# Perceiver block: cross-attention, selective-scan mixer and top-8 routed experts

A Trainium2 kernel in raw Bass, and a series of changes to it. Each change is traced through the code, then its result is given.

The kernel runs a mixer phase, an expert phase and a combine phase. In the mixer, `G` walks over attention strips, 16 slots to each of 16 pairs of batches, while the mixer work of earlier pairs is spread over the same slots. Small tensor-engine products share three PSUM banks in `ring`: `JOBS` lists every use in order, `NUMBER` picks the bank, and `FREED` counts the jobs that each evacuating engine has to free. The tensor engine's `take` waits until the job three places earlier has been freed, and the evacuating engine waits on `ring_full` before it reads the bank. Other semaphores such as `exp_done`, `max_done`, `pv_done`, `dve_q` and `routed` order strips, links within one engine's chains and the scatter of routed rows.

## The inputs

The reference program's inputs, by name, type and shape:

~~~text
x: float32 [32, 64, 256]
ctx_2048: float32 [32, 1601, 256]
L0_xattn_wq: float32 [256, 256]
L0_xattn_bq: float32 [256]
L0_xattn_wkv: float32 [512, 256]
L0_xattn_bkv: float32 [512]
L0_xattn_wp: float32 [256, 256]
L0_xattn_bp: float32 [256]
L0_attn_x_proj_w: float32 [160, 256]
L0_attn_dt_proj_w: float32 [256, 128]
L0_attn_dt_proj_b: float32 [256]
L0_attn_A_log: float32 [256, 16]
L0_attn_D_param: float32 [256]
L0_ffn_gate_w: float32 [64, 256]
L0_ffn_w_gate: float32 [64, 96, 256]
L0_ffn_w_up: float32 [64, 96, 256]
L0_ffn_w_down: float32 [64, 256, 96]
~~~

## The kernel

This version passes the check below. Parts that the changes do not touch are left out, as marked.

~~~python
from contextlib import ExitStack
import numpy as np
import concourse.bass as bass
from concourse import mybir
F32 = mybir.dt.float32
F32R = mybir.dt.float32r
BF16 = mybir.dt.bfloat16
U32 = mybir.dt.uint32
ALU = mybir.AluOpType
ACT = mybir.ActivationFunctionType
AX = mybir.AxisListType
P = 128
B, N, D = 32, 64, 256
M = 1601
H, DH = 16, 16
DT = D // P
TOK = B * N
PAIRS = TOK // P
HG = 8
STRIPS = 4
KT = (M + P - 1) // P
NS, R = 16, 128
E, TOPK, FF = 64, 8, 96
CAP = 2 * TOK * TOPK // E
CT = CAP // P
MAGIC = 12582912.0
EPS = 1e-5
STEPS = 4
SLOTS = STEPS * STRIPS
V_UNITS = [[2 * u, 2 * u + 1] for u in range(KT // 2 - 1)] + [[KT - 1], [KT - 3, KT - 2]]
BANKS = 3
WIDTHS = [4, 3, 3, 3]
NO_VALUES = ()
ALL_STRIPS = PAIRS * SLOTS
CLEARS = 2 * SLOTS
Y_CLEARS = 16
XW = D + 2 * TOPK
NO_PLACE = TOK * TOPK
QUADS = 4
CK = 2 * ((M + 2 * QUADS - 1) // (2 * QUADS))
MC = QUADS * CK
CK_LAST = M - (QUADS - 1) * CK
LOWEST = -3.0e38
LAG = 4
LEAD = 6
OF = 4
BATCHES = B
PART_AT = {1: (1, 0), 2: (1, 1), 3: (1, 2), 4: (1, 3), 7: (2, 0), 8: (2, 1), 10: (2, 2), 11: (2, 3)}
LOAD_AT = {2: (2, 0), 3: (2, 1), 4: (2, 2), 5: (2, 3), 8: (3, 0), 9: (3, 1), 11: (3, 2), 12: (3, 3)}
END = SLOTS * (PAIRS + 1) + LAG
LAST = PAIRS - 1
MIX = {(4, 0): ["O3"], (5, 0): ["oqT"], (5, 1): ["proj"], (6, 0): ["ln2T"], (6, 1): ["xp"], (6, 2): ["dt"],
       (8, 2): ["XQ"], (9, 2): ["Q"], (10, 2): ["O0"], (14, 2): ["O1"], (1, 0): ["yT"], (1, 2): ["O2"],
       (2, 0): ["ln3T"], (2, 1): ["logits"], (3, 2): ["pos"]}
QS = NS // 4
UNITS = 2 * NS // QS
FIRST_DECAY = 4
SUMMED_LATE = ()
def mixer_at(G):
    i, slot = divmod(G, SLOTS)
    p, m = (i - 1, slot - LAG) if slot >= LAG else (i - 2, slot - LAG + SLOTS)
    return (p, m) if 0 <= p < PAIRS else (None, m)
def group(n, k):
    first = sum(WIDTHS[(n + 1 + j) % STRIPS] for j in range(k))
    return range(first, first + WIDTHS[(n + 1 + k) % STRIPS])
def in_flight(G):
    return [(G - 1 - k, k) for k in range(STRIPS) if 0 <= G - 1 - k < ALL_STRIPS]
def values_at(G):
    i, slot = divmod(G, SLOTS)
    if 2 <= slot <= 8 and i < PAIRS:
        return i, 1, slot - 2
    if slot >= 10 and i + 1 < PAIRS:
        return i + 1, 0, slot - 10
    if slot == 0 and 0 < i < PAIRS:
        return i, 0, len(V_UNITS) - 1
    return None
def small_at(G, place):
    i, slot = divmod(G, SLOTS)
    p = mixer_at(G)[0]
    jobs = []
    names = MIX.get((slot, place), [])
    if i == PAIRS and slot in (3, 4) and place == 0:
        names = ["O3"] if slot == 3 else []
    for name in names:
        if name in ("O0", "O1", "O2", "O3"):
            n = (i if name in ("O0", "O1") else i - 1) * STEPS + int(name[1])
            if 0 <= n < PAIRS * STEPS:
                jobs.append(("O", n))
        elif name in ("XQ", "Q"):
            if i + 1 < PAIRS:
                jobs.append((name, i + 1))
        elif p is not None:
            jobs.append((name, p))
    return jobs
def jobs_at(G):
    turns = [("T", G, k) for k in range(STRIPS)] if 0 < G <= ALL_STRIPS else []
    v = [("V",) + values_at(G)] if values_at(G) else []
    keys = [("K", G + LEAD)] if G + LEAD < ALL_STRIPS else []
    if G % SLOTS in NO_VALUES:
        return turns + small_at(G, 0) + keys + small_at(G, 1)
    return turns[:2] + small_at(G, 0) + v + turns[2:] + small_at(G, 1) + keys + small_at(G, 2)
def freed_by(job):
    return "act" if job[0] in ("T", "K") or job[0] == "V" and job[2] == 1 else "dve"
START = [("K", 0), ("K", 1), ("XQ", 0), ("K", 2), ("Q", 0), ("K", 3), ("K", 4), ("K", 5)]
JOBS = (START + [("V", 0, 0, unit) for unit in range(len(V_UNITS))]
        + [job for G in range(END) for job in jobs_at(G)])
NUMBER = {job: n for n, job in enumerate(JOBS)}
FREED = {}
for by in ("act", "dve"):
    FREED.update({job: n + 1 for n, job in enumerate(j for j in JOBS if freed_by(j) == by)})
def full_at(*job):
    return NUMBER[job] + 1
def free_at(*job):
    return FREED[job]
def bank_of(*job):
    return NUMBER[job] % BANKS
def held_by(*job):
    return JOBS[NUMBER[job] - BANKS] if NUMBER[job] >= BANKS else None
def part_at(G, at):
    i, slot = divmod(G, SLOTS)
    if slot not in at:
        return None
    ahead, c = at[slot]
    return (2 * i + ahead, c) if 2 * i + ahead < BATCHES else None
def multiplied_at(n, t):
    return next(n + 1 + k for k in range(STRIPS) if t in group(n, k))
UNIT_NAMES = [f"{u // 4}{u % 4}" for u in range(8)]
DVE_ORDER = (["OQ", "X2", "V2", "LN2", "Z", "EZ", "U"] + ["S" + u for u in UNIT_NAMES] + ["V3", "LN3", "LOGITS", "SEL"])
ACT_ORDER = ["EXPZ", "LNZ"] + ["AB" + u for u in UNIT_NAMES] + ["PROBS"]
POOL_ORDER = ["R2"] + ["BX" + u for u in UNIT_NAMES] + ["R3"]
Q_LINKS = 9
B_LINKS, ROUTE_LINKS = 58, 9
def in_order(order):
    def at(i, name):
        return i * len(order) + order.index(name) + 1
    return at
dve_at, act_at, pool_at = (in_order(o) for o in (DVE_ORDER, ACT_ORDER, POOL_ORDER))
def keys_in(t):
    return min(P, MC - t * P)
def after(eng, sem, value):
    if isinstance(value, int) and value <= 0:
        return
    eng.wait_ge(sem, value)
class Chain:
    def __init__(self, eng, sem, turn, per, pause=None):
        self.eng, self.sem, self.base, self.per, self.n, self.pause = eng, sem, turn * per, per, 0, pause
# ... lines 147 to 155 left out
    def end(self):
        assert self.n == self.per, self.n
def mixer_phase(nc, io, dram):
    with ExitStack() as ctx:
        def sb(name, shape, dt=F32):
            return ctx.enter_context(nc.sbuf_tensor("sb_" + name, shape, dt))
        def sem(name):
            return ctx.enter_context(nc.semaphore(name))
# ... lines 164 to 177 left out
        A = sb("A", [P, DT, NS])
# ... lines 179 to 186 left out
        K = [sb(f"K{n}", [P, CK]) for n in range(OF)]
        V = [sb(f"V{n}", [P, KT, D]) for n in range(2)]
        q_f = sb("q_f", [P, 2, DT, N])
        q_own = sb("q_own", [P, STEPS, 2, N])
        Q = [sb(f"Q{n}", [P, STRIPS, 2, 2, N]) for n in range(2)]
# ... lines 192 to 196 left out
        OT = [sb(f"OT{n}", [P, P]) for n in range(2)]
# ... lines 198 to 209 left out
        BCT = sb("BCT", [2 * NS, P])
        BC = sb("BC", [P, 2 * NS, P])
# ... lines 212 to 239 left out
        S = ctx.enter_context(nc.psum_tensor("S", [P, 2048], F32))
        ring = [ctx.enter_context(nc.psum_tensor(f"W{n}", [P, 512], F32)) for n in range(BANKS)]
        O = ctx.enter_context(nc.psum_tensor("O", [P, 512], F32))
# ... lines 243 to 303 left out
        DTB, DP = range(2)
        scores_of = S[:].rearrange("p (c k) -> p c k", c=QUADS)[:, :, 0:CK]
        def step_of(n):
            j, s = divmod(n % SLOTS, STRIPS)
            return divmod(j, DT) + (s,)
        @block.sync
        def _(sp):
# ... lines 311 to 350 left out
            for G in range(END):
# ... lines 352 to 364 left out
                if slot == 0 and nxt:
                    sp.wait_ge(ring_full, full_at("XQ", i))
                    sp.dma_start(x_q[:], x_rows(i + 1)).then_inc(x_in, 16)
                if slot == 3 and 1 <= i <= PAIRS:
# ... lines 369 to 372 left out
                if m == 2 and p is not None:
                    sp.wait_ge(ring_free["dve"], free_at("xp", p))
                    sp.dma_start(dram["bc"], BCT[:]).then_inc(bc_out, 16)
                    sp.wait_ge(bc_out, 16 * (p + 1))
# ... lines 377 to 386 left out
        def _(pool):
# ... lines 388 to 390 left out
            pool.memset(ones[:], 1.0).then_inc(consts, 1)
            pool.memset(neg_half[:], -0.5).then_inc(consts, 1)
            pool.iota(iota_e[:], [[1, E]], base=0, channel_multiplier=0,
                      allow_small_or_imprecise_dtypes=True).then_inc(consts, 1)
# ... lines 395 to 409 left out
            def rstd_q(i):
                pool.wait_ge(var_up, i + 1)
                pool.tensor_tensor(st[:, 1:2], st[:, 0:1], neg_half[:], ALU.pow).then_inc(rstd_up, 1)
            def part_q(i):
                pool.wait_ge(q_f_up, i + 1)
                for half in range(2):
                    after(pool, q_in[half], 16 * QUADS * i)
                of_heads = (q_f[:].rearrange("p b g n -> p (b g) n").unsqueeze(2).to_broadcast([P, STEPS, 2, N]),
                            headmask[:].unsqueeze(1).unsqueeze(3).to_broadcast([P, STEPS, 2, N]))
                pool.tensor_tensor(q_own[:], *of_heads, ALU.mult).then_inc(q_up, 1)
            def scan_input(p, unit):
                h, q = divmod(unit, NS // QS)
                if unit == 0:
                    pool.wait_ge(dve_up, dve_at(p, "U"))
                    pool.wait_ge(b_in, (p + 1) * 16)
                if h == 1:
                    pool.wait_ge(dve_y, p * UNITS + q + 1)
                mine = slice(q * QS, (q + 1) * QS)
                pool.tensor_tensor(bx[:, mine, :], u[:, h, :].unsqueeze(1).to_broadcast([P, QS, P]), BC[:, mine, :],
                                   ALU.mult).then_inc(pool_up, 1)
            def scatter(p):
                if p == 0:
                    pool.wait_ge(xe_clear, 16 * CLEARS)
                pool.wait_ge(routed, p + 1)
                pool.tensor_tensor(pause_p[:], neg_half[:], neg_half[:], ALU.add).then_inc(idx_seen, 1)
                pool.wait_ge(idx_seen, p + 1)
                for t in range(TOPK):
                    pool.indirect_dma_start(
                        dram["xe"], bass.IndirectOffsetOnAxis(ap=sc_idx[:, t:t + 1], axis=0),
                        row3[:], None, bounds_check=E * CAP - 1, oob_is_err=False).then_inc(scattered, 16)
            rstd_q(0)
            part_q(0)
            for i in range(PAIRS + 2):
                ended, prev, nxt = i >= 2, 1 <= i <= PAIRS, i + 1 < PAIRS
                if ended:
                    pool.wait_ge(dve_up, dve_at(i - 2, "V3"))
                    pool.tensor_tensor(st[:, 17:18], st[:, 16:17], neg_half[:], ALU.pow).then_inc(pool_up, 1 if i - 2 < LAST else 1 + UNITS)
                if nxt:
                    rstd_q(i + 1)
                if prev:
                    pool.wait_ge(dve_up, dve_at(i - 1, "V2"))
                    pool.tensor_tensor(st[:, 9:10], st[:, 8:9], neg_half[:], ALU.pow).then_inc(pool_up, 1)
                if ended:
                    scatter(i - 2)
                if prev and i < PAIRS:
                    for unit in range(UNITS // 2):
                        scan_input(i - 1, unit)
                if nxt:
                    part_q(i + 1)
                if prev and i < PAIRS:
                    for unit in range(UNITS // 2, UNITS):
                        scan_input(i - 1, unit)
            pool.wait_ge(scattered, 16 * TOPK * PAIRS)
        @block.tensor
        def _(pe):
            def take(*job):
                had = held_by(*job)
                if had is not None:
                    pe.wait_ge(ring_free[freed_by(had)], free_at(*had))
                return ring[bank_of(*job)]
            pe.wait_ge(consts, 11)
# ... lines 471 to 477 left out
            def turn_x(pair):
                W = take("XQ", pair)
# ... lines 480 to 483 left out
            def q_mm(pair):
                W = take("Q", pair)
                pe.wait_ge(ring_free["dve"], free_at("XQ", pair))
                for g in range(DT):
                    for k in range(DT):
# ... lines 489 to 491 left out
            def k_mm(n):
                batch, g, c = n // (2 * QUADS), n // QUADS % DT, n % QUADS
                W = take("K", n)
# ... lines 495 to 502 left out
            def v_mm(pair, b, unit):
                W = take("V", pair, b, unit)
                last = min(MC, (V_UNITS[unit][-1] + 1) * P) - 1
                pe.wait_ge(ctx_lo_up, (2 * pair + b) * QUADS + last // CK + 1)
                products = [(x, w, k) for x, w in ((ctx_hi, wkv_hi), (ctx_hi, wkv_lo), (ctx_lo, wkv_hi)) for k in range(DT)]
                for n, t in enumerate(V_UNITS[unit]):
# ... lines 509 to 512 left out
            def scores(n):
                half, g, s = step_of(n)
                if s == 0 and g == 0:
                    pe.wait_ge(q_in[half], 16 * QUADS * (n // SLOTS + 1))
                pe.wait_ge(k_in[n % OF], 16 * QUADS * (n // OF + 1))
                after(pe, exp_done, n)
# ... lines 519 to 524 left out
            def turn(G, k):
                n = G - 1
                W = take("T", G, k)
                if k == 0:
                    pe.wait_ge(exp_done, n + 1)
                for at, t in enumerate(group(n, k)):
                    ins = pe.transpose(W[0:keys_in(t), at * P:(at + 1) * P],
                                       probs[n % 2][:, t * P:t * P + keys_in(t)], ident[:])
                ins.then_inc(ring_full, 1)
            def times_v(G):
                strips = in_flight(G)
                if G <= ALL_STRIPS:
                    pe.wait_ge(ring_free["act"], free_at("T", G, 0))
                    if (G - 1) % (2 * STRIPS) == 0:
                        last = ("V", (G - 1) // SLOTS, step_of(G - 1)[0], len(V_UNITS) - 1)
                        pe.wait_ge(ring_free[freed_by(last)], free_at(*last))
                    after(pe, ot_up, G - STRIPS)
                else:
                    pe.wait_ge(ring_free["act"], free_at("T", ALL_STRIPS, STRIPS - 1))
                for at in range(WIDTHS[G % STRIPS]):
                    for n, k in strips:
                        b, g, s = step_of(n)
                        t = group(n, k)[at]
                        ins = pe.matmul(O[32 * s:32 * s + 32, 0:P],
                                        V[b][0:keys_in(t), t, g * P + 32 * s:g * P + 32 * s + 32],
                                        probsT[k][n % (k + 1)][0:keys_in(t), at * P:(at + 1) * P],
                                        start=(t == 0), stop=(t == KT - 1))
                ins.then_inc(pv_done, 1)
            def turn_o(step):
                W = take("O", step)
                pe.wait_ge(ot_up, (step + 1) * STRIPS)
                pe.transpose(W[:, 0:P], OT[step % 2][:], ident[:]).then_inc(ring_full, 1)
            def turn_two(p, name, src, ready, value):
                W = take(name, p)
# ... lines 559 to 562 left out
            def rest(name, p):
                if name == "oqT":
                    turn_two(p, "oqT", lambda k: oq[:, k * P:(k + 1) * P], dve_up, dve_at(p, "OQ"))
                if name == "proj":
                    W = take("proj", p)
                    pe.wait_ge(ring_free["dve"], free_at("oqT", p))
                    for k in range(DT):
                        ins = pe.matmul(W[:, 0:D], oqT[:, k, :], wpT[:, k, :], start=(k == 0), stop=(k == DT - 1))
# ... lines 571 to 573 left out
                if name == "xp":
                    W = take("xp", p)
                    pe.wait_ge(ring_free["dve"], free_at("ln2T", p))
                    for k in range(DT):
                        pe.matmul(W[:, 0:P], xpT[:, k, 0:R], ln2T[:, k, :], start=(k == 0), stop=(k == DT - 1))
# ... lines 579 to 582 left out
                if name == "dt":
                    W = take("dt", p)
                    pe.wait_ge(ring_free["dve"], free_at("xp", p))
                    for h in range(DT):
                        ins = pe.matmul(W[:, h * P:(h + 1) * P], dpT[:, h * P:(h + 1) * P], dlT[:], start=True, stop=True)
# ... lines 588 to 592 left out
                if name == "logits":
                    W = take("logits", p)
                    pe.wait_ge(ring_free["dve"], free_at("ln3T", p))
                    for k in range(DT):
                        ins = pe.matmul(W[:, 0:E], ln3T[:, k, :], gateT[:, k, :], start=(k == 0), stop=(k == DT - 1))
                    ins.then_inc(ring_full, 1)
                if name == "pos":
                    W = take("pos", p)
# ... lines 601 to 603 left out
            def last_sums(unit):
# ... lines 605 to 607 left out
                W = ring[bank_of("yT", LAST)]
                pe.wait_ge(dve_y, LAST * UNITS + unit + 1)
                if q == 0:
                    pe.matmul(W[:, h * P:(h + 1) * P], y[:, h, :], ident[:], start=True, stop=False)
# ... lines 612 to 617 left out
            turn_w(wq_rows, S, 1)
            pe.wait_ge(kv_in, 16 * len(kv_loads))
            for name, n in START:
                if name == "K":
# ... lines 622 to 629 left out
            turn_w(wp_rows, O, 3)
            pe.wait_ge(w_in, 16 * len(loads))
            pe.wait_ge(wq_set, 4)
            def small(G, place):
# ... lines 634 to 675 left out
        def _(act):
            act.preload_act_table_set("natural_log_exp_and_others")
            def part_ctx(batch, c):
                act.wait_ge(ctx_in[c], 16 * (batch + 1))
                if batch > 0:
                    act.wait_ge(ring_full, full_at("K", (batch - 1) * 2 * QUADS + QUADS + c))
                own = slice(c * CK, (c + 1) * CK)
                act.activation(ctx_hi[:, :, own], ctx_t[:, :, own], ACT.Copy).then_inc(ctx_hi_up, 1)
            def k_up(n):
                four, c = divmod(n, QUADS)
                g = four % DT
                act.wait_ge(ring_full, full_at("K", n))
                if c == 0 and four >= 2:
                    for half in range(OF):
# ... lines 690 to 692 left out
            def turned(G, k):
                n = G - 1
                act.wait_ge(ring_full, full_at("T", G, k))
                after(act, pv_done, G - 1)
                wide = len(group(n, k)) * P
                act.activation(probsT[k][n % (k + 1)][:, 0:wide], ring[bank_of("T", G, k)][:, 0:wide], ACT.Copy)\
                   .then_inc(ring_free["act"], 1)
            def soft(n):
                act.wait_ge(max_done, n + 1)
                if n > 1:
                    act.wait_ge(ring_full, full_at("T", n - 1, STRIPS - 1))
                slot = n % SLOTS
                act.activation(probs[n % 2][:].rearrange("p (c k) -> p c k", c=QUADS), scores_of, ACT.Exp, bias=negmax[:, slot:slot + 1],
                               accum_out=den[:, slot:slot + 1]).then_inc(exp_done, 1)
            def v_up(pair, b, unit):
                tiles = V_UNITS[unit]
                act.wait_ge(ring_full, full_at("V", pair, b, unit))
                if pair > 0:
                    last = (pair - 1) * SLOTS + (b + 1) * 2 * STRIPS
                    act.wait_ge(pv_done, max(multiplied_at(n, t) for n in range(last - STRIPS, last) for t in tiles))
                act.activation(V[b][0:keys_in(tiles[-1]), tiles[0]:tiles[-1] + 1, :].rearrange("p t d -> p (t d)"),
                                ring[bank_of("V", pair, b, unit)][0:keys_in(tiles[-1]), 0:len(tiles) * D], ACT.Copy).then_inc(ring_free["act"], 1)
            def ot_up_(n):
                s = n % STRIPS
                act.wait_ge(pv_done, n + STRIPS)
                if s == 0 and n >= 2 * STRIPS:
                    act.wait_ge(ring_full, full_at("O", n // STRIPS - 2))
                act.activation(OT[n // STRIPS % 2][32 * s:32 * s + 32, :], O[32 * s:32 * s + 32, 0:P], ACT.Copy).then_inc(ot_up, 1)
            def decay(p, unit, part):
                h, q = divmod(unit, NS // QS)
                if part == 0:
                    act.wait_ge(dve_up, dve_at(p, "U" if h == 0 else "S" + UNIT_NAMES[unit - 4]))
                for n in range(part * QS // 2, (part + 1) * QS // 2):
                    ins = act.activation(abar[q][:, n, :], dt_[:, h, :], ACT.Exp, scale=A[:, h, q * QS + n:q * QS + n + 1])
                if part == 1:
                    ins.then_inc(act_up, 1)
            act.wait_ge(kv_in, 16 * len(kv_loads))
            act.activation(wkv_hi[:], wkv_in[:], ACT.Copy).then_inc(wkv_hi_up, 1)
            for c in range(QUADS):
                part_ctx(0, c)
            for n in range(LEAD):
                k_up(n)
            act.wait_ge(w_in, 16 * len(loads))
            act.activation(A[:], A[:], ACT.Exp).then_inc(a_set, 1)
            act.wait_ge(a_set, 1)
            act.mul(A[:], A[:], -1.0).then_inc(a_set, 1)
            act.wait_ge(a_set, 2)
            for G in range(END):
# ... lines 741 to 753 left out
                    turned(G, 2)
                scanned = p is not None and 0 <= m - FIRST_DECAY < UNITS
                if scanned:
                    decay(p, m - FIRST_DECAY, 0)
                if G < ALL_STRIPS:
                    soft(G)
                if m == 3 and p is not None:
                    act.wait_ge(dve_up, dve_at(p, "Z"))
                    act.activation(ez, negz, ACT.Exp).then_inc(act_up, 1)
                if values_at(G) and values_at(G)[1] == 1:
                    v_up(*values_at(G))
                if strip and G % SLOTS not in NO_VALUES:
                    turned(G, 2)
                if m == 3 and p is not None:
                    act.wait_ge(dve_up, dve_at(p, "EZ"))
                    act.activation(lz, ez1, ACT.Ln).then_inc(act_up, 1)
                if strip:
                    turned(G, 3)
                if G + LEAD < ALL_STRIPS:
                    k_up(G + LEAD)
                if scanned:
                    decay(p, m - FIRST_DECAY, 1)
                if m == 14 and p is not None:
                    act.wait_ge(dve_up, dve_at(p, "LOGITS"))
                    act.wait_ge(ring_free["dve"], free_at("logits", p))
                    act.activation(pr[:], pr2[:], ACT.Exp, bias=st[:, 24:25], accum_out=st[:, 25:26])\
                       .then_inc(act_up, 1)
        @block.vector
        def _(dve):
# ... lines 783 to 793 left out
            def moments(link, x, s0, bn0):
                link.carried(dve.bn_stats(st[:, bn0:bn0 + 6], x))
                link(dve.bn_aggr(st[:, bn0 + 6:bn0 + 8], st[:, bn0:bn0 + 6]))
                return dve.tensor_scalar(st[:, s0:s0 + 1], st[:, bn0 + 7:bn0 + 8], EPS, None, ALU.add)
            def bank(*job):
                return ring[bank_of(*job)]
            dve.memset(S[:, 512 * (QUADS - 1) + CK_LAST:512 * (QUADS - 1) + CK], LOWEST).then_inc(lowest, 1)
# ... lines 801 to 819 left out
            def moments_q(pair):
                link = Chain(dve, dve_q, pair, Q_LINKS, pause_q[:])
                dve.wait_ge(x_in, 16 * (pair + 1))
                moments(link, x_q[:], 0, 32).then_inc(var_up, 1)
                return link
            def norm_q(pair, link):
                dve.wait_ge(rstd_up, pair + 1)
                link(dve.tensor_scalar(lnq[:], x_q[:], st[:, 38:39], st[:, 1:2], ALU.subtract, ALU.mult))
                scale_of(link, lnq[:], 2)
            def round_q(link):
                rounded(link, lnq[:], lnq[:], 2).then_inc(lnq_up, 1)
            def x_up(pair):
                dve.wait_ge(ring_full, full_at("XQ", pair))
                dve.tensor_copy(xqT[:].rearrange("p k t -> p (k t)"), bank("XQ", pair)[:, 0:D]).then_inc(ring_free["dve"], 1)
            def q_out(pair):
                dve.wait_ge(ring_full, full_at("Q", pair))
                after(dve, q_up, pair)
                for g in range(DT):
                    ins = dve.tensor_scalar(q_f[:, :, g, :], bank("Q", pair)[:, g * P:(g + 1) * P].rearrange("p (b n) -> p b n", b=2),
                                            q_cols[:, g:g + 1], DH ** -0.5, ALU.add, ALU.mult)
                ins.then_inc(ring_free["dve"], 1)
                dve.wait_ge(ring_free["dve"], free_at("Q", pair))
                dve.memset(pause_q[:], 0.0).then_inc(q_f_up, 1)
            def part_low(batch, c):
                dve.wait_ge(ctx_hi_up, batch * QUADS + c + 1)
                own = slice(c * CK, (c + 1) * CK)
                dve.tensor_tensor(ctx_lo[:, :, own], ctx_t[:, :, own], ctx_hi[:, :, own].bitcast(F32), ALU.subtract).then_inc(ctx_lo_up, 1)
            def v_up(pair, b, unit):
                tiles = V_UNITS[unit]
                dve.wait_ge(ring_full, full_at("V", pair, b, unit))
                if pair > 0:
                    last = (pair - 1) * SLOTS + (b + 1) * 2 * STRIPS
                    dve.wait_ge(pv_done, max(multiplied_at(n, t) for n in range(last - STRIPS, last) for t in tiles))
                dve.tensor_copy(V[b][0:keys_in(tiles[-1]), tiles[0]:tiles[-1] + 1, :].rearrange("p t d -> p (t d)"),
                                bank("V", pair, b, unit)[0:keys_in(tiles[-1]), 0:len(tiles) * D]).then_inc(ring_free["dve"], 1)
            def strip_max(n):
                slot = n % SLOTS
                dve.wait_ge(s_done, n + 1)
                dve.tensor_reduce(negmax[:, slot:slot + 1], scores_of, AX.XY, ALU.max, negate=True).then_inc(max_done, 1)
            def norm_o(step):
                j = step % STEPS
                b, g = divmod(j, 2)
                W = bank("O", step)
                rd = rden[:, STRIPS * j:STRIPS * (j + 1)]
                dve.wait_ge(exp_done, (step + 1) * STRIPS)
                dve.reciprocal(rd, den[:, STRIPS * j:STRIPS * (j + 1)]).then_inc(dve_o, 1)
                dve.wait_ge(dve_o, step + 1)
                dve.wait_ge(ring_full, full_at("O", step))
                for h in range(2):
                    rows = slice(h * N, (h + 1) * N)
                    ins = dve.tensor_tensor(
                        o_tok[b * N:(b + 1) * N, g * P:(g + 1) * P].rearrange("n (s h d) -> n s h d", h=2, d=DH)[:, :, h, :],
                        W[rows, 0:P].rearrange("n (s h d) -> n s h d", h=2, d=DH)[:, :, h, :],
                        rd[rows, :].unsqueeze(2).to_broadcast([N, STRIPS, DH]), ALU.mult)
                ins.then_inc(ring_free["dve"], 1)
            def copy_out(name, p, dst):
                dve.wait_ge(ring_full, full_at(name, p))
                dve.tensor_copy(dst, bank(name, p)[:, 0:D]).then_inc(ring_free["dve"], 1)
# ... lines 878 to 912 left out
            def sum_unit(p, unit, link):
                h, q = divmod(unit, NS // QS)
                mine = bx[:, q * QS:(q + 1) * QS, :]
                link(dve.tensor_tensor(mine[:, 0:2, :], mine[:, 0:2, :], mine[:, 2:4, :], ALU.add))
                link(dve.tensor_tensor(mine[:, 0, :], mine[:, 0, :], mine[:, 1, :], ALU.add))
                if q == 0:
                    dve.scalar_tensor_tensor(y[:, h, :], ln2T[:, h, :], cols[:, DP, h:h + 1], mine[:, 0, :], ALU.mult, ALU.add)\
                       .then_inc(dve_y, 1)
                else:
                    dve.wait_ge(dve_y, p * UNITS + unit)
                    dve.tensor_tensor(y[:, h, :], y[:, h, :], mine[:, 0, :], ALU.add).then_inc(dve_y, 1)
            def up(ins):
                ins.then_inc(dve_up, 1)
            def rest_a(p, m, link):
                if m == 2:
                    copy_out("ln2T", p, ln2T[:].rearrange("p k t -> p (k t)"))
                if m == 3:
                    W = bank("dt", p)
                    dve.wait_ge(ring_full, full_at("dt", p))
                    link(dve.tensor_scalar(z[:, 0, :], W[:, 0:P], cols[:, DTB, 0:1], None, ALU.add))
                    dve.tensor_scalar(z[:, 1, :], W[:, P:2 * P], cols[:, DTB, 1:2], None, ALU.add).then_inc(ring_free["dve"], 1)
                    dve.wait_ge(ring_free["dve"], free_at("dt", p))
                    up(dve.scalar_tensor_tensor(negz, z[:], -1.0, z[:], ALU.mult, ALU.min))
                if m == 13:
                    after(dve, x3_out, 16 * p)
                    dve.wait_ge(ring_full, full_at("yT", p))
                    dve.tensor_tensor(x3[:], bank("yT", p)[:, 0:D], x2[:], ALU.add).then_inc(ring_free["dve"], 1)
                    dve.wait_ge(ring_free["dve"], free_at("yT", p))
                    up(moments(link, x3[:], 16, 48))
                if m == 14:
                    copy_out("ln3T", p, ln3T[:].rearrange("p k t -> p (k t)"))
                if m == 15:
                    dve.wait_ge(act_up, act_at(p, "PROBS"))
                    link(dve.reciprocal(st[:, 26:27], st[:, 25:26]))
                    link.carried(dve.tensor_scalar(pr[:], pr[:], st[:, 26:27], None, ALU.mult))
                    link.carried(dve.max(top[:], pr[:]))
                    link.carried(dve.max_index(topi[:], top[:], pr[:]))
                    link(dve.match_replace(pr2[:], top[:], pr[:], -1.0))
                    up(dve.tensor_scalar(sel[:], pr2[:], 0.0, None, ALU.is_lt))
            def rest_b(p, m, link):
# ... lines 953 to 972 left out
                if m == 2:
# ... lines 974 to 976 left out
                    W = bank("xp", p)
                    dve.wait_ge(ring_full, full_at("xp", p))
                    link(dve.tensor_copy(dlT[:], W[:, 0:P]))
                    dve.tensor_copy(BCT[:], W[0:2 * NS, P:2 * P]).then_inc(ring_free["dve"], 1)
# ... lines 981 to 993 left out
                if m == 14:
                    dve.wait_ge(ring_full, full_at("logits", p))
                    up(dve.tensor_reduce(st[:, 24:25], bank("logits", p)[:, 0:E], AX.X, ALU.max, negate=True))
                    dve.tensor_copy(pr2[:], bank("logits", p)[:, 0:E]).then_inc(ring_free["dve"], 1)
            def rest_c(p, m, link):
                if m == 15:
                    W = bank("pos", p)
                    dve.wait_ge(ring_full, full_at("pos", p))
                    link(dve.tensor_tensor(slotv[:], W[:, 0:E], base_e[:], ALU.add))
                    dve.tensor_tensor(base_e[:], W[:, E:2 * E], base_e[:], ALU.add).then_inc(ring_free["dve"], 1)
            early_route = []
            idx, slot_, pos, ok, out_ = (topf[:, n, :] for n in range(5))
            def find_slot(t):
                return dve.scalar_tensor_tensor(junk[:, t, :], iota_e[:], idx[:, t:t + 1], slotv[:], ALU.is_equal,
                                                ALU.mult, accum_out=slot_[:, t:t + 1])
            def route_begin(p):
                link = Chain(dve, dve_r, p, ROUTE_LINKS)
                link(dve.tensor_copy(idx, topi[:]))
                for t in range(TOPK):
                    ins = find_slot(t)
                link(ins)
                return link
            def route_end(p, link):
                link(dve.scalar_tensor_tensor(pos, idx, -float(CAP), slot_, ALU.mult, ALU.add))
                link(dve.tensor_scalar(ok, pos, float(CAP), None, ALU.is_lt))
                link(dve.tensor_tensor(scores_all[:, bass.ds(p * TOPK, TOPK)], top[:], ok, ALU.mult))
                link(dve.tensor_scalar(row3[:, D:D + TOPK], idx, 1.0, None, ALU.add))
                link(dve.tensor_scalar(row3[:, D + TOPK:XW], tokid[:], float(p * P * TOPK), None, ALU.add))
                link(dve.tensor_scalar(out_, ok, -float(2 * E * CAP), float(2 * E * CAP), ALU.mult, ALU.add))
                dve.tensor_tensor(out_, out_, slot_, ALU.add).then_inc(dve_r, 1)
                dve.wait_ge(dve_r, p * ROUTE_LINKS + ROUTE_LINKS)
                after(dve, scattered, 16 * TOPK * p)
                dve.tensor_copy(sc_idx[:], out_).then_inc(routed, 1)
            q_link = moments_q(0)
            dve.wait_ge(wq_in, 16)
            round_w(wq_rows, 0)
            dve.wait_ge(kv_in, 16 * len(kv_loads))
            dve.wait_ge(wkv_hi_up, 1)
            dve.tensor_tensor(wkv_lo[:], wkv_in[:], wkv_hi[:].bitcast(F32), ALU.subtract).then_inc(wkv_lo_up, 1)
# ... lines 1033 to 1040 left out
            for name, n in START:
                if name == "XQ":
                    x_up(0)
                if name == "Q":
                    q_out(0)
            dve.wait_ge(w_in, 16 * len(loads))
            for unit in range(len(V_UNITS)):
                v_up(0, 0, unit)
                if unit in (1, 3):
                    round_w(wp_rows, unit // 2)
            turned_wp()
            dve.wait_ge(wq_set, 4)
            dve.wait_ge(lowest, 1)
            for G in range(END):
                i, slot = divmod(G, SLOTS)
                p, m = mixer_at(G)
                mix, nxt = p is not None, i + 1 < PAIRS
                v = values_at(G)
                for job in small_at(G - 1, 2) if G > 0 else []:
                    if job[0] == "O":
                        norm_o(job[1])
                    if job[0] == "XQ":
                        x_up(job[1])
                    if job[0] == "Q":
                        q_out(job[1])
                if mix and m == 3:
                    rest_a(p, m, link)
                if G < ALL_STRIPS:
                    strip_max(G)
                if m == 0:
                    link = Chain(dve, dve_b, p, B_LINKS, pause[:]) if mix else None
                for job in small_at(G, 0):
                    if job[0] == "O":
                        norm_o(job[1])
                    if job[0] == "oqT":
                        copy_out("oqT", p, oqT[:].rearrange("p k t -> p (k t)"))
                if mix and m < 15 and m != 3:
                    rest_a(p, m, link)
                if v and v[1] == 0:
                    v_up(*v)
                if slot == 6 and 2 <= i < PAIRS:
                    route_link = route_begin(i - 2)
                if slot == 7 and nxt:
                    round_q(q_link)
                if mix and m == 15:
                    rest_a(p, m, link)
                if mix:
                    rest_b(p, m, link)
                    if p == LAST and 0 <= m - FIRST_DECAY - 1 < UNITS:
                        last_unit(m - FIRST_DECAY - 1)
                    elif 0 <= m - FIRST_DECAY - 1 < UNITS:
                        scan_unit(p, m - FIRST_DECAY - 1, link)
                        if m - FIRST_DECAY - 1 not in SUMMED_LATE:
                            sum_unit(p, m - FIRST_DECAY - 1, link)
                if slot == 6 and 2 <= i < PAIRS:
                    route_end(i - 2, route_link)
                if part_at(G, PART_AT):
                    part_low(*part_at(G, PART_AT))
                if mix:
                    if p < LAST and m - FIRST_DECAY - 1 in SUMMED_LATE:
                        sum_unit(p, m - FIRST_DECAY - 1, link)
                    rest_c(p, m, link)
                if slot == 1 and nxt:
                    q_link = moments_q(i + 1)
                if slot == 2 and nxt:
                    norm_q(i + 1, q_link)
                if mix and m == 15 and p < LAST:
                    link.end()
            route_end(PAIRS - 1, route_begin(PAIRS - 1))
def expert_phase(nc, io, dram):
    with ExitStack() as ctx:
        def sb(name, shape, dt=F32):
            return ctx.enter_context(nc.sbuf_tensor("sb_" + name, shape, dt))
        def sem(name):
            return ctx.enter_context(nc.semaphore(name))
        X3_AT = E // 2
        AHEAD = 2
        DEEP = 4
        PLACES = 2 * DEEP
# ... lines 1120 to 1133 left out
        XT = [ctx.enter_context(nc.psum_tensor(f"XT{k}", [P, CAP], F32)) for k in range(DT)]
        G = ctx.enter_context(nc.psum_tensor("G", [P, CAP], F32))
        U = ctx.enter_context(nc.psum_tensor("U", [P, CAP], F32))
        Y = ctx.enter_context(nc.psum_tensor("Y", [P, CT, D], F32))
# ... lines 1138 to 1308 left out
def combine_phase(nc, io, dram, out):
    with ExitStack() as ctx:
        def sb(name, shape, dt=F32):
            return ctx.enter_context(nc.sbuf_tensor("sb_" + name, shape, dt))
        def sem(name):
            return ctx.enter_context(nc.semaphore(name))
        DEEP = 4
        ON_PE = 4
        HERE = TOPK - ON_PE
        STEPS_HERE = HERE + 1
# ... lines 1319 to 1322 left out
        summed = [ctx.enter_context(nc.psum_tensor(f"summed{n}", [P, D], F32)) for n in range(2)]
# ... lines 1324 to 1334 left out
        def _(pool):
            pool.memset(ident[:], 0.0).then_inc(ident_up, 1)
            pool.wait_ge(ident_up, 1)
            pool.affine_select(out=ident[:], in_=ident[:], compare_op=ALU.not_equal, fill=1.0, base=0,
                               pattern=[[-1, P]], channel_multiplier=1).then_inc(ident_up, 1)
        @block.scalar
        def _(act):
            act.wait_ge(ident_up, 2)
            for i in range(PAIRS):
                if i >= 2:
                    act.wait_ge(sum_up, i - 1)
                for k in range(ON_PE):
                    ins = act.activation(diag[i % 2][:, k, :], ident[:], ACT.Copy, scale=score(i, HERE + k))
                ins.then_inc(diag_up, 1)
        @block.tensor
        def _(pe):
            for i in range(PAIRS):
                n, turn = i % DEEP, i // DEEP + 1
                pe.wait_ge(diag_up, i + 1)
                if i >= 2:
                    pe.wait_ge(acc_up, STEPS_HERE * (i - 1))
                pe.wait_ge(y_in[n], 16 * turn)
                for k in range(ON_PE):
                    ins = pe.matmul(summed[i % 2][:], diag[i % 2][:, k, :], rows[n][:, HERE + k, :],
                                    start=(k == 0), stop=(k == ON_PE - 1))
                ins.then_inc(sum_up, 1)
        @block.sync
        def _(sp):
            def load(i):
                n = i % DEEP
                after(sp, acc_up, STEPS_HERE * (i - DEEP + 1))
                sp.dma_start(rows[n][:], dram["y"][i * P * TOPK:(i + 1) * P * TOPK, :].rearrange("(p k) d -> p k d", p=P)).then_inc(y_in[n], 16)
            for i in range(DEEP - 1):
                load(i)
            for i in range(PAIRS):
                if i + DEEP - 1 < PAIRS:
                    load(i + DEEP - 1)
                sp.wait_ge(acc_up, STEPS_HERE * (i + 1))
                sp.dma_start(out[i * P:(i + 1) * P, :], acc[:, i, :]).then_inc(o_out[i % DEEP], 16)
            for n in range(DEEP):
                sp.wait_ge(o_out[n], 16 * (PAIRS // DEEP))
        @block.vector
        def _(dve):
            dve.wait_ge(dram["x3_in"], 16)
            for i in range(PAIRS):
                n, turn = i % DEEP, i // DEEP + 1
                dve.wait_ge(y_in[n], 16 * turn)
                for t in range(HERE):
                    dve.scalar_tensor_tensor(acc[:, i, :], rows[n][:, t, :], score(i, t), acc[:, i, :],
                                             ALU.mult, ALU.add).then_inc(acc_up, 1)
                    dve.wait_ge(acc_up, i * STEPS_HERE + t + 1)
                dve.wait_ge(sum_up, i + 1)
                dve.tensor_tensor(acc[:, i, :], summed[i % 2][:], acc[:, i, :], ALU.add).then_inc(acc_up, 1)
def perceiver(nc, ins, out):
    with ExitStack() as ctx:
        dram = {
            "bc": nc.dram_tensor("bc_scratch", (2 * NS, P), F32).ap(),
            "x3": nc.dram_tensor("x3_scratch", (TOK, D), F32).ap(),
            "xe": nc.dram_tensor("xe_scratch", (E * CAP, XW), F32).ap(),
            "y": nc.dram_tensor("y_scratch", (TOK * TOPK, D), F32).ap(),
            "scores_sb": ctx.enter_context(nc.sbuf_tensor("scores_all", [P, PAIRS * TOPK], F32)),
        }
        mixer_phase(nc, ins, dram)
        dram["x3_sb"] = ctx.enter_context(nc.sbuf_tensor("x3_all", [P, PAIRS, D], F32))
        dram["x3_in"] = ctx.enter_context(nc.semaphore("x3_in"))
# ... lines 1400 to 1421 left out
def kernel(**inputs):
# ... lines 1423 to 1426 left out
    for name, a in laid_out(inputs).items():
        a = np.ascontiguousarray(a)
        arrays[name] = a
        ins[name] = nc.dram_tensor(name, a.shape, mybir.dt.from_np(a.dtype), kind="ExternalInput").ap()
    out = nc.dram_tensor("out", (TOK, D), F32, kind="ExternalOutput").ap()
# ... lines 1432 to 1435 left out
~~~

## The check

Each version is built for the chip and then run in the instruction-level simulator with its race detector on. The run must end, and the outputs must be finite and agree with the reference within bounds. A version can fail by a data race (a PSUM bank conflict among them), a semaphore race, a deadlock, NaN or inf, wrong values, a read of memory that it has not written, or a refusal by the build. The simulator fills memory that was never written with NaN and refuses most reads of bytes that still belong to an earlier tile.

## Change 1, to the kernel above

~~~diff
--- before.py
+++ after.py
@@ -100,7 +100,7 @@
         return turns + small_at(G, 0) + keys + small_at(G, 1)
     return turns[:2] + small_at(G, 0) + v + turns[2:] + small_at(G, 1) + keys + small_at(G, 2)
 def freed_by(job):
-    return "act" if job[0] in ("T", "K") or job[0] == "V" and job[2] == 1 else "dve"
+    return "act" if job[0] in ("T", "K") else "dve"
 START = [("K", 0), ("K", 1), ("XQ", 0), ("K", 2), ("Q", 0), ("K", 3), ("K", 4), ("K", 5)]
 JOBS = (START + [("V", 0, 0, unit) for unit in range(len(V_UNITS))]
         + [job for G in range(END) for job in jobs_at(G)])
@@ -704,14 +704,6 @@
                 slot = n % SLOTS
                 act.activation(probs[n % 2][:].rearrange("p (c k) -> p c k", c=QUADS), scores_of, ACT.Exp, bias=negmax[:, slot:slot + 1],
                                accum_out=den[:, slot:slot + 1]).then_inc(exp_done, 1)
-            def v_up(pair, b, unit):
-                tiles = V_UNITS[unit]
-                act.wait_ge(ring_full, full_at("V", pair, b, unit))
-                if pair > 0:
-                    last = (pair - 1) * SLOTS + (b + 1) * 2 * STRIPS
-                    act.wait_ge(pv_done, max(multiplied_at(n, t) for n in range(last - STRIPS, last) for t in tiles))
-                act.activation(V[b][0:keys_in(tiles[-1]), tiles[0]:tiles[-1] + 1, :].rearrange("p t d -> p (t d)"),
-                                ring[bank_of("V", pair, b, unit)][0:keys_in(tiles[-1]), 0:len(tiles) * D], ACT.Copy).then_inc(ring_free["act"], 1)
             def ot_up_(n):
                 s = n % STRIPS
                 act.wait_ge(pv_done, n + STRIPS)
@@ -760,8 +752,6 @@
                 if m == 3 and p is not None:
                     act.wait_ge(dve_up, dve_at(p, "Z"))
                     act.activation(ez, negz, ACT.Exp).then_inc(act_up, 1)
-                if values_at(G) and values_at(G)[1] == 1:
-                    v_up(*values_at(G))
                 if strip and G % SLOTS not in NO_VALUES:
                     turned(G, 2)
                 if m == 3 and p is not None:
@@ -1076,7 +1066,7 @@
                         copy_out("oqT", p, oqT[:].rearrange("p k t -> p (k t)"))
                 if mix and m < 15 and m != 3:
                     rest_a(p, m, link)
-                if v and v[1] == 0:
+                if v:
                     v_up(*v)
                 if slot == 6 and 2 <= i < PAIRS:
                     route_link = route_begin(i - 2)
~~~

The change makes `freed_by` return `"dve"` for every `V` job, removes `v_up` from the scalar engine and lets the vector engine's `v_up` evacuate the units of both batches. Two things are to be checked: whether the vector engine's increments of `ring_free["dve"]` come in the order of `JOBS` that `FREED` counts, and whether `times_v` waits on the semaphore that the last write of `V[1]` now increments.

`jobs_at` puts the `V` job after `small_at(G, 0)` and before `small_at(G, 1)`, and `values_at` gives `b` = 1 the slots 2 to 8. In each `G` the vector engine first frees the `O`, `XQ` and `Q` jobs of `small_at(G - 1, 2)`, and `dt` through `rest_a` at `m == 3`. Place 0 follows: `ln3T` in slot 2, `O3` in 4, `oqT` in 5, `ln2T` in 6. Then comes `v_up`, and after it `rest_b` with `logits`, `proj` or `xp` and `rest_c` with `pos`. That is the order of `JOBS`. For pair 0 the counts are `XQ` 1, `Q` 2, batch 0's units 3 to 9 and batch 1's units 10 to 16.

In `times_v`, `last` is unit 6 of the batch that strip `G - 1` begins, and the wait reads `ring_free[freed_by(last)]`. `freed_by` answers `"dve"`, so at `G` = 9 the tensor engine waits for 16 on the semaphore that the copies into `V[1]` raise. Each copy adds one, so 16 stands for all seven units. A later rewrite is held by the `pv_done` wait inside `v_up`.

Verdict: it passes the check.

Result: the version passed the check.

## Change 2, on top of change 1

This one passes the check and is taken as given; a later change starts from it.

~~~diff
--- before.py
+++ after.py
@@ -536,8 +536,7 @@
                 if G <= ALL_STRIPS:
                     pe.wait_ge(ring_free["act"], free_at("T", G, 0))
                     if (G - 1) % (2 * STRIPS) == 0:
-                        last = ("V", (G - 1) // SLOTS, step_of(G - 1)[0], len(V_UNITS) - 1)
-                        pe.wait_ge(ring_free[freed_by(last)], free_at(*last))
+                        pe.wait_ge(ring_free["dve"], free_at("V", (G - 1) // SLOTS, step_of(G - 1)[0], len(V_UNITS) - 1))
                     after(pe, ot_up, G - STRIPS)
                 else:
                     pe.wait_ge(ring_free["act"], free_at("T", ALL_STRIPS, STRIPS - 1))
~~~

## Change 3, to the kernel above

~~~diff
--- before.py
+++ after.py
@@ -100,7 +100,7 @@
         return turns + small_at(G, 0) + keys + small_at(G, 1)
     return turns[:2] + small_at(G, 0) + v + turns[2:] + small_at(G, 1) + keys + small_at(G, 2)
 def freed_by(job):
-    return "act" if job[0] in ("T", "K") or job[0] == "V" and job[2] == 1 else "dve"
+    return "act" if job[0] in ("T", "K") else "dve"
 START = [("K", 0), ("K", 1), ("XQ", 0), ("K", 2), ("Q", 0), ("K", 3), ("K", 4), ("K", 5)]
 JOBS = (START + [("V", 0, 0, unit) for unit in range(len(V_UNITS))]
         + [job for G in range(END) for job in jobs_at(G)])
@@ -536,8 +536,7 @@
                 if G <= ALL_STRIPS:
                     pe.wait_ge(ring_free["act"], free_at("T", G, 0))
                     if (G - 1) % (2 * STRIPS) == 0:
-                        last = ("V", (G - 1) // SLOTS, step_of(G - 1)[0], len(V_UNITS) - 1)
-                        pe.wait_ge(ring_free[freed_by(last)], free_at(*last))
+                        pe.wait_ge(ring_free["dve"], free_at("V", (G - 1) // SLOTS, step_of(G - 1)[0], len(V_UNITS) - 1))
                     after(pe, ot_up, G - STRIPS)
                 else:
                     pe.wait_ge(ring_free["act"], free_at("T", ALL_STRIPS, STRIPS - 1))
@@ -1076,7 +1075,7 @@
                         copy_out("oqT", p, oqT[:].rearrange("p k t -> p (k t)"))
                 if mix and m < 15 and m != 3:
                     rest_a(p, m, link)
-                if v and v[1] == 0:
+                if v:
                     v_up(*v)
                 if slot == 6 and 2 <= i < PAIRS:
                     route_link = route_begin(i - 2)
~~~

The change makes `freed_by` return `"dve"` for every `V` job, makes `times_v` wait on `ring_free["dve"]` and lets the vector engine call `v_up` for both batches. Two things are to be checked: whether the wait in `times_v` covers every write of `V[b]`, and whether each `V` job with `b` equal to 1 is evacuated by one engine alone, so that `ring_free["act"]` keeps the counts in `FREED`.

The scalar engine keeps its own `v_up`, called under `if values_at(G) and values_at(G)[1] == 1:`. Its copy writes `V[1]` and raises `ring_free["act"]`. The wait in `times_v` at `G` = 9 is for 16 on `ring_free["dve"]`, which the scalar engine's copy does not raise, and the scalar engine's write of unit 6 is outside it.

The break comes earlier. `("V", 0, 1, 0)` has `NUMBER` 23: bank 2, `full_at` 24. At `G` = 2 both engines wait for `ring_full` 24 and both read all partitions of `ring[2]`. The scalar engine's last tie to the vector engine is `max_done` 3 in `soft(2)`, raised by `strip_max(2)`, which the vector engine issues before its `v_up`. Nothing orders the two copies. The Trainium skill's page on PSUM counts two engines in one bank and quadrant as a collision, reads against reads included.

The same scalar copy also lifts `ring_free["act"]` to 15, the number of `("T", 2, 2)`, one job too soon. That follows the unordered reads.

Verdict: it fails with a data race.

Result: the version failed with a data race.

~~~text
PsumBankConflict: PSUM bank conflict (core 0): Activation READ(W2) and the earlier DVE READ(W2) both use PSUM bank 6, partitions 0-31, and nothing orders them: the earlier instruction is DVE instruction #66 and engine Activation is only synchronized with DVE instructions through #65. Two engines may not access one 2048-byte PSUM bank within the same 32-partition quadrant at the same time, reads included and whether or not their bytes overlap (here partitions 0-127 on DVE and 0-127 on Activation): the bank is one single-ported RAM per partition and the hardware does not arbitrate. On trn2 the NEFF runs to completion and NRT reports TRAINIUM_NC_ERROR_TYPE_PSUM_COLLISION (NRT_EXEC_COMPLETED_WITH_ERR, code 1004), a colliding read can return corrupted data and a colliding Activation or DVE write is mostly dropped; measured for every pairing of a PE write, an Activation read or write and a DVE read or write in one block, clean across quadrants and across banks. Order the two with a semaphore wait, or put them on different banks. (neuron-cc's scheduler fences such pairs, in a pass concourse does not run; Tile serializes the accesses to each PSUM bank.)
[cut]
~~~

## Change 4, on top of change 2

~~~diff
--- before.py
+++ after.py
@@ -48,10 +48,11 @@
 PART_AT = {1: (1, 0), 2: (1, 1), 3: (1, 2), 4: (1, 3), 7: (2, 0), 8: (2, 1), 10: (2, 2), 11: (2, 3)}
 LOAD_AT = {2: (2, 0), 3: (2, 1), 4: (2, 2), 5: (2, 3), 8: (3, 0), 9: (3, 1), 11: (3, 2), 12: (3, 3)}
 END = SLOTS * (PAIRS + 1) + LAG
+FREED_FIRST = (5, 10)
 LAST = PAIRS - 1
-MIX = {(4, 0): ["O3"], (5, 0): ["oqT"], (5, 1): ["proj"], (6, 0): ["ln2T"], (6, 1): ["xp"], (6, 2): ["dt"],
-       (8, 2): ["XQ"], (9, 2): ["Q"], (10, 2): ["O0"], (14, 2): ["O1"], (1, 0): ["yT"], (1, 2): ["O2"],
-       (2, 0): ["ln3T"], (2, 1): ["logits"], (3, 2): ["pos"]}
+MIX = {(4, 0): ["O3"], (5, 0): ["oqT"], (5, 1): ["proj"], (6, 0): ["ln2T"], (6, 1): ["xp"], (7, 0): ["dt"],
+       (9, 0): ["XQ"], (9, 2): ["Q"], (10, 0): ["O0"], (14, 0): ["O1"], (1, 0): ["yT"],
+       (2, 0): ["O2", "ln3T"], (2, 1): ["logits"], (3, 2): ["pos"]}
 QS = NS // 4
 UNITS = 2 * NS // QS
 FIRST_DECAY = 4
@@ -427,13 +428,14 @@
                 mine = slice(q * QS, (q + 1) * QS)
                 pool.tensor_tensor(bx[:, mine, :], u[:, h, :].unsqueeze(1).to_broadcast([P, QS, P]), BC[:, mine, :],
                                    ALU.mult).then_inc(pool_up, 1)
-            def scatter(p):
-                if p == 0:
+            def scatter(p, part):
+                if p == 0 and part == 0:
                     pool.wait_ge(xe_clear, 16 * CLEARS)
-                pool.wait_ge(routed, p + 1)
-                pool.tensor_tensor(pause_p[:], neg_half[:], neg_half[:], ALU.add).then_inc(idx_seen, 1)
-                pool.wait_ge(idx_seen, p + 1)
-                for t in range(TOPK):
+                if part == 0:
+                    pool.wait_ge(routed, p + 1)
+                    pool.tensor_tensor(pause_p[:], neg_half[:], neg_half[:], ALU.add).then_inc(idx_seen, 1)
+                    pool.wait_ge(idx_seen, p + 1)
+                for t in range(part * TOPK // 4, (part + 1) * TOPK // 4):
                     pool.indirect_dma_start(
                         dram["xe"], bass.IndirectOffsetOnAxis(ap=sc_idx[:, t:t + 1], axis=0),
                         row3[:], None, bounds_check=E * CAP - 1, oob_is_err=False).then_inc(scattered, 16)
@@ -449,16 +451,19 @@
                 if prev:
                     pool.wait_ge(dve_up, dve_at(i - 1, "V2"))
                     pool.tensor_tensor(st[:, 9:10], st[:, 8:9], neg_half[:], ALU.pow).then_inc(pool_up, 1)
-                if ended:
-                    scatter(i - 2)
                 if prev and i < PAIRS:
                     for unit in range(UNITS // 2):
                         scan_input(i - 1, unit)
                 if nxt:
                     part_q(i + 1)
-                if prev and i < PAIRS:
-                    for unit in range(UNITS // 2, UNITS):
-                        scan_input(i - 1, unit)
+                for part in range(4):
+                    if ended and i != PAIRS:
+                        scatter(i - 2, part)
+                    if prev and i < PAIRS:
+                        scan_input(i - 1, UNITS // 2 + part)
+                if i == PAIRS:
+                    for part in range(4):
+                        scatter(i - 2, part)
             pool.wait_ge(scattered, 16 * TOPK * PAIRS)
         @block.tensor
         def _(pe):
@@ -1045,25 +1050,21 @@
                 p, m = mixer_at(G)
                 mix, nxt = p is not None, i + 1 < PAIRS
                 v = values_at(G)
-                for job in small_at(G - 1, 2) if G > 0 else []:
+                for job in small_at(G, 0) if slot in FREED_FIRST else []:
                     if job[0] == "O":
                         norm_o(job[1])
-                    if job[0] == "XQ":
-                        x_up(job[1])
-                    if job[0] == "Q":
-                        q_out(job[1])
-                if mix and m == 3:
-                    rest_a(p, m, link)
+                    if job[0] == "oqT":
+                        copy_out("oqT", p, oqT[:].rearrange("p k t -> p (k t)"))
                 if G < ALL_STRIPS:
                     strip_max(G)
                 if m == 0:
                     link = Chain(dve, dve_b, p, B_LINKS, pause[:]) if mix else None
-                for job in small_at(G, 0):
+                for job in small_at(G, 0) if slot not in FREED_FIRST else []:
                     if job[0] == "O":
                         norm_o(job[1])
-                    if job[0] == "oqT":
-                        copy_out("oqT", p, oqT[:].rearrange("p k t -> p (k t)"))
-                if mix and m < 15 and m != 3:
+                if slot == 9 and nxt:
+                    x_up(i + 1)
+                if mix and m < 15:
                     rest_a(p, m, link)
                 if v:
                     v_up(*v)
@@ -1082,9 +1083,11 @@
                         if m - FIRST_DECAY - 1 not in SUMMED_LATE:
                             sum_unit(p, m - FIRST_DECAY - 1, link)
                 if slot == 6 and 2 <= i < PAIRS:
-                    route_end(i - 2, route_link)
+                    route_link = route_begin(i - 2)
                 if part_at(G, PART_AT):
                     part_low(*part_at(G, PART_AT))
+                if slot == 9 and nxt:
+                    q_out(i + 1)
                 if mix:
                     if p < LAST and m - FIRST_DECAY - 1 in SUMMED_LATE:
                         sum_unit(p, m - FIRST_DECAY - 1, link)
@@ -1093,6 +1096,8 @@
                     q_link = moments_q(i + 1)
                 if slot == 2 and nxt:
                     norm_q(i + 1, q_link)
+                if slot == 4 and nxt:
+                    round_q(q_link)
                 if mix and m == 15 and p < LAST:
                     link.end()
             route_end(PAIRS - 1, route_begin(PAIRS - 1))
~~~

The change moves several `MIX` jobs, reorders the vector engine's work around them, edits the calls of `route_begin`, `route_end` and `round_q`, and issues `scatter` in four parts between `scan_input` calls. Two things are to be checked: whether `round_q` runs once per pair, as `dve_q` and `lnq_up` count, and whether every pair gets one `route_begin` and one `route_end`, so that `dve_r` and `routed` reach the awaited values.

The version it starts from calls `round_q(q_link)` under `if slot == 7 and nxt:`. The diff leaves that line and adds the same call under `if slot == 4 and nxt:`. Both hand one link to `rounded` and both raise `lnq_up`. `Chain` sets its base to `turn * per`, so each pair owns `Q_LINKS` = 9 counts of `dve_q`, and pair 2 counts from 18. In iteration 0, slot 4 completes pair 1's nine counts and slot 7 adds more, so `dve_q` is past 18 before pair 2 begins.

In iteration 1, slot 1, `moments_q(2)` issues `bn_stats` into `st[:, 32:38]`. The count that should hold `bn_aggr` back is already there, so it reads those columns unordered against the write. The Trainium skill's VectorE page says the flush between instructions does not make such a read safe.

For the routes, a second `route_begin(i - 2)` replaces `route_end(i - 2, route_link)`, so `routed` lacks the 1 that `scatter(0, 0)` awaits. That belongs to iteration 2, behind the read above.

Verdict: it fails with a data race.

Result: the version failed with a data race.

~~~text
RaceCondition: Single-core race (core 0)
READ(sb_st) without proper synchronization with prior op WRITE(sb_st) which is DVE instruction #123, but this READ is only synchronized with DVE instructions through #120.
Prior Instruction I-25699 : DVE BNStats wait:S[x_in]>=48 out=[dt.float32@sb_st_set+32:[[64, 128], [1, 6]]] in=[dt.float32@sb_x_q_set:[[256, 128], [1, 256]]]  update:S[dve_q]++1
Current Instruction I-25702 : DVE BNStatsAggregate out=[dt.float32@sb_st_set+38:[[64, 128], [1, 2]]] in=[dt.float32@sb_st_set+32:[[64, 128], [1, 6]]]  update:S[dve_q]++1
~~~
